# A change to a kernel

A Trainium2 kernel in raw Bass. Each change is traced through the code before it is run; then its result is given, and at the end why.

## The inputs

From the reference program:

~~~python
kernel_name = 'mk_seq_preln_d4_jaxref_r8_3aa8cc'
~~~

The reference program's inputs, by name, type and shape:

~~~text
L0_attn_x: float32 [2, 1024, 128]
L0_attn_gamma_in: float32 [128]
L0_attn_Wq: float32 [128, 1024]
L0_attn_Wk: float32 [128, 1024]
L0_attn_Wv: float32 [128, 1024]
L0_attn_gnn_w: float32 [2, 64, 64]
L0_attn_gnn_b: float32 [2, 64]
L0_attn_lin_w: float32 [64, 64]
L0_attn_lin_b: float32 [64]
L0_attn_Wo: float32 [1024, 128]
L0_attn_gamma_out: float32 [128]
L0_ffn_W1: float32 [128, 512]
L0_ffn_b1: float32 [512]
L0_ffn_quantum_phases: float32 [512]
L0_ffn_quantum_weights_real: float32 [512]
L0_ffn_quantum_weights_imag: float32 [512]
L0_ffn_W2: float32 [512, 128]
L0_ffn_b2: float32 [128]
L1_attn_w_qkv: float32 [192, 128]
L1_attn_w_out: float32 [128, 64]
L1_attn_b_out: float32 [128]
L1_ffn_Wg: float32 [128, 8]
L1_ffn_bg: float32 [8]
L1_ffn_W1: float32 [8, 128, 128]
L1_ffn_b1: float32 [8, 128]
L1_ffn_W2: float32 [8, 128, 128]
L1_ffn_b2: float32 [8, 128]
L2_attn_wg_w: float32 [128, 128]
L2_attn_wg_b: float32 [128]
L2_attn_wq_w: float32 [128, 128]
L2_attn_wq_b: float32 [128]
L2_attn_wk_w: float32 [128, 128]
L2_attn_wk_b: float32 [128]
L2_attn_wv_w: float32 [128, 128]
L2_attn_wv_b: float32 [128]
L2_attn_out_w: float32 [128, 128]
L2_attn_out_b: float32 [128]
L2_ffn_router_w: float32 [8, 128]
L2_ffn_wg: float32 [8, 128, 512]
L2_ffn_wu: float32 [8, 128, 512]
L2_ffn_wd: float32 [8, 512, 128]
L3_attn_W_in: float32 [128, 512]
L3_attn_conv_w: float32 [256, 4]
L3_attn_conv_b: float32 [256]
L3_attn_W_x: float32 [256, 40]
L3_attn_W_dt: float32 [8, 256]
L3_attn_b_dt: float32 [256]
L3_attn_A_log: float32 [256, 16]
L3_attn_D: float32 [256]
L3_attn_W_out: float32 [256, 128]
L3_ffn_gate_w: float32 [8, 128]
L3_ffn_gate_b: float32 [8]
L3_ffn_expert_bias: float32 [8]
L3_ffn_w1: float32 [8, 128, 512]
L3_ffn_b1: float32 [8, 512]
L3_ffn_w2: float32 [8, 512, 128]
L3_ffn_b2: float32 [8, 128]
~~~

## The kernel

This version passes the check below. Parts that the changes do not touch are left out, as marked.

~~~python
from contextlib import ExitStack
import concourse.bass as bass
from concourse import mybir
ALU = mybir.AluOpType
ACT = mybir.ActivationFunctionType
F32 = mybir.dt.float32
F32R = mybir.dt.float32r
BF16 = mybir.dt.bfloat16
I32 = mybir.dt.int32
AX_X = mybir.AxisListType.X
P = 128
NB = 2
SEQ = 1024
TOK = NB * SEQ
TT = TOK // P
ST = SEQ // P
EPS = 1e-5
class Count:
    def __init__(self, sem, start=0):
        self.sem = sem
        self.n = start
    def mark(self, ins, by=1):
        ins.then_inc(self.sem, by)
        self.n = self.n + by
    def then_wait(self, eng, ins):
        self.mark(ins)
        eng.wait_ge(self.sem, self.n)
# ... lines 28 to 32 left out
def ln_stats(dve, step, work, src, tiles, waits=None):
# ... lines 34 to 56 left out
def scope(nc, ctx, name):
    used = []
    def clear():
        nc.clear_and_free_semaphores(used)
        nc.all_engine_barrier()
    ctx.callback(clear)
    def sb(n, shape, dt=F32):
        return ctx.enter_context(nc.sbuf_tensor(f"{name}_{n}", shape, dt))
    def pb(n, shape, dt=F32):
        return ctx.enter_context(nc.psum_tensor(f"{name}_{n}", shape, dt))
    def sem(n):
        used.append(nc.alloc_semaphore(f"{name}_{n}"))
        return used[-1]
    return sb, pb, sem
def prenorm(nc, name, x, xnT, ident, rounds=1, gamma=None, xn_keep=None):
    with ExitStack() as ctx:
        sb, pb, sem = scope(nc, ctx, name)
        xn = xn_keep if xn_keep is not None else sb("xn", [P, TT, P])
        work = ln_work(sb, name, TT)
        bank = [pb(f"turned{n}", [P, 4, P]) for n in range(4)]
        step_done, ve_ready, root_ready = sem("step"), sem("ve_ready"), sem("root_ready")
        xn_ready, turned_ready, kept = sem("xn_ready"), sem("turned_ready"), sem("kept")
        block = ctx.enter_context(nc.Block(no_gpsimd_drain=True))
# ... lines 80 to 97 left out
        def _(act):
            for r in range(rounds):
                act.wait_ge(ve_ready, r + 1)
                act.activation(work["sd"][:, :], work["ve"][:, :], ACT.Sqrt).then_inc(root_ready, 1)
            for g in range(4):
                act.wait_ge(turned_ready, g + 1)
                act.activation(xnT[:, g * 512:(g + 1) * 512], bank[g][:, :, :].rearrange("p a b -> p (a b)"),
                               ACT.Copy, scale=1.0 if gamma is None else gamma).then_inc(kept, 1)
        @block.tensor
        def _(pe):
            for g in range(4):
                for j in range(4):
                    pe.wait_ge(xn_ready, 4 * g + j + 1)
                    mm = pe.transpose(bank[g][:, j, :], xn[:, 4 * g + j, :], ident[:, :])
                mm.then_inc(turned_ready, 1)
HEADS, DH = 16, 64
PAIRS = HEADS // 2
SCALE0 = DH ** -0.5
def l0_attention(nc, d, x, xnT, ident, const):
    with ExitStack() as ctx:
        sb, pb, sem = scope(nc, ctx, "l0a")
# ... lines 119 to 133 left out
        E = sb("E", [P, 2, 36 * P])
# ... lines 135 to 146 left out
        OT = sb("OT", [P, PAIRS, SEQ])
# ... lines 148 to 153 left out
        Y = sb("Y", [P, ST, P])
# ... lines 155 to 160 left out
        const_in, w_in, pool_step = sem("const_in"), sem("w_in"), sem("pool_step")
# ... lines 162 to 176 left out
        dve_step, dve_out, y_ready, y_kept = sem("dve_step"), sem("dve_out"), sem("y_ready"), sem("y_kept")
# ... lines 178 to 190 left out
        block = ctx.enter_context(nc.Block(no_gpsimd_drain=True))
# ... lines 192 to 664 left out
            def keep_out(n, pair, c):
                dve.wait_ge(ot_ready, n * 2 - (1 - c))
                flat = OT[:, :, :].rearrange("p a b -> p (a b)")
                if isinstance(pair, int):
                    dst = OT[:, pair - 1, c * 512:(c + 1) * 512]
                else:
                    dst = flat[:, bass.ds(pair * SEQ + (c * 512 - SEQ), 512)]
                dve.tensor_scalar(dst, prod[:, :], linb[:, :], None, ALU.add).then_inc(ot_kept, 1)
# ... lines 673 to 728 left out
def l0_ffn(nc, d, x, xnT):
    F = d["f0_w1"].shape[1]
    FC = F // P
    with ExitStack() as ctx:
        sb, pb, sem = scope(nc, ctx, "l0f")
        w1, w2 = sb("w1", [P, F]), sb("w2", [P, FC, P])
        vec = sb("vec", [P, 4, FC])
        b2 = sb("b2", [P, P])
# ... lines 737 to 739 left out
        hid = [pb(f"hid{n}", [P, 512]) for n in range(2)]
        outp = [pb(f"outp{n}", [P, 4, P]) for n in range(2)]
        w_in, bias_added = sem("w_in"), sem("bias_added")
        hid_ready, hid_kept, y_ready, sine_done = sem("hid_ready"), sem("hid_kept"), sem("y_ready"), sem("sine_done")
        q_ready, act_ready, out_ready, out_kept = sem("q_ready"), sem("act_ready"), sem("out_ready"), sem("out_kept")
        dve_step, angle_ready, trig_ready = sem("dve_step"), sem("angle_ready"), sem("trig_ready")
        items = [(g, c) for g in range(4) for c in range(FC)]
        block = ctx.enter_context(nc.Block(no_gpsimd_drain=True))
        @block.sync
        def _(sp):
            for dst, src in ((w1, d["f0_w1"]), (vec, d["f0_vec"]), (w2, d["f0_w2"]), (b2, d["f0_b2"].partition_broadcast(P))):
                sp.dma_start(dst[:], src).then_inc(w_in, 16)
        @block.gpsimd
        def _(pool):
            pool.wait_ge(w_in, 64)
            pool.tensor_tensor(x[:, :, :], x[:, :, :], b2[:, :].unsqueeze(1).broadcast_to([P, TT, P]),
                               ALU.add).then_inc(bias_added, 1)
# ... lines 757 to 824 left out
            def down(g):
                if g >= 2:
                    pe.wait_ge(out_kept, g - 1)
                for c in range(FC):
                    pe.wait_ge(act_ready, FC * g + c + 1)
                    for t in range(4):
                        mm = pe.matmul(outp[g % 2][:, t, :], a[:, g % 2, c, t * P:(t + 1) * P], w2[:, c, :],
                                       start=(c == 0 and t == 0), stop=(c == FC - 1), skip_group_check=True)
                mm.then_inc(out_ready, 1)
# ... lines 834 to 841 left out
def l1_attention(nc, d, x, xnT, ident):
    DI = d["a1_out"].shape[0]
    scale = DI ** -0.5
    with ExitStack() as ctx:
        sb, pb, sem = scope(nc, ctx, "l1a")
# ... lines 847 to 850 left out
        E = sb("E", [P, 2, 36 * P])
# ... lines 852 to 857 left out
        w_in, pool_step, dve_step, bf_ready = sem("w_in"), sem("pool_step"), sem("dve_step"), sem("bf_ready")
# ... lines 859 to 869 left out
        block = ctx.enter_context(nc.Block(no_gpsimd_drain=True))
        @block.sync
        def _(sp):
            for dst, src in ((wqkv[:, :], d["a1_qkv"]), (maskf[:, :], d["cmask"]), (wout[0:DI, :], d["a1_out"]),
                             (wout[DI:2 * DI, :], d["a1_out"]), (bout[:, :], d["a1_bout"].partition_broadcast(P))):
                sp.dma_start(dst, src).then_inc(w_in, 16)
        @block.gpsimd
        def _(pool):
            pool.memset(V1[:, :, :, DI:DI + 1], 1.0).then_inc(pool_step, 1)
            pool.wait_ge(pool_step, 1)
            pool.memset(ka[DI:DI + 1, :, :], 1.0).then_inc(pool_step, 1)
            pool.wait_ge(pool_step, 2)
            pool.wait_ge(w_in, 80)
            pool.tensor_tensor(x[:, :, :], x[:, :, :], bout[:, :].unsqueeze(1).broadcast_to([P, TT, P]),
                               ALU.add).then_inc(pool_step, 1)
            for b in range(2):
                for jt in range(ST):
                    pool.wait_ge(exp_done, ST * b + jt + 1)
                    tile = e_tile(b, jt, jt)
                    pool.affine_select(out=tile, in_=tile, compare_op=ALU.is_ge, fill=0.0, base=0,
                                       pattern=[[1, P]], channel_multiplier=-1).then_inc(masked, 1)
# ... lines 891 to 1026 left out
NE = 8
def first_best(dve, step, pick, score, best, rank, prio, shape):
    step.then_wait(dve, dve.tensor_reduce(best, score, AX_X, ALU.max))
    step.then_wait(dve, dve.tensor_tensor(rank, score, spread(best, shape), ALU.is_ge))
    step.then_wait(dve, dve.tensor_tensor(rank, rank, prio, ALU.mult))
    step.then_wait(dve, dve.tensor_reduce(best, rank, AX_X, ALU.max))
    step.then_wait(dve, dve.tensor_tensor(pick, rank, spread(best, shape), ALU.is_equal))
# ... lines 1034 to 1036 left out
        sb, pb, sem = scope(nc, ctx, name)
        wg, b2 = sb("wg", [P, NE]), sb("b2", [NE, P])
        bias = [sb(f"bias{n}", [P, NE]) for n in range(len(bkeys))]
        prio = sb("prio", [P, NE])
        score, rank, best = sb("score", [P, TT, NE]), sb("rank", [P, TT, NE]), sb("best", [P, TT])
        pickT = sb("pickT", [NE, TT, P])
        lg = pb("lg", [P, TT, NE])
        pt = [pb(f"pt{n}", [NE, 4, P]) for n in range(2)]
        bb = [pb(f"bb{n}", [P, 4, P]) for n in range(2)]
        w_in, lg_ready, dve_step, pick_ready = sem("w_in"), sem("lg_ready"), sem("dve_step"), sem("pick_ready")
        pt_ready, pt_kept, bb_ready, bb_added = sem("pt_ready"), sem("pt_kept"), sem("bb_ready"), sem("bb_added")
        block = ctx.enter_context(nc.Block(no_gpsimd_drain=True))
        NW = 16 * (3 + len(bkeys))
        @block.sync
        def _(sp):
            sp.dma_start(wg[:, :], d[wkey]).then_inc(w_in, 16)
            sp.dma_start(b2[:, :], d[b2key]).then_inc(w_in, 16)
            sp.dma_start(prio[:, :], d["prio"].partition_broadcast(P)).then_inc(w_in, 16)
            for t, k in zip(bias, bkeys):
                sp.dma_start(t[:, :], d[k].partition_broadcast(P)).then_inc(w_in, 16)
# ... lines 1057 to 1076 left out
        def _(act):
            for g in range(4):
                act.wait_ge(pt_ready, g + 1)
                act.activation(pickT[:, 4 * g:4 * g + 4, :], pt[g % 2][:, :, :], ACT.Copy).then_inc(pt_kept, 1)
# ... lines 1081 to 1097 left out
def experts_dense(nc, name, kind, d, keys, x, xnT, cw):
    upkeys, b1key, downkey = keys
    NU = len(upkeys)
    F = d[upkeys[0]].shape[1]
    FC = F // P
    with ExitStack() as ctx:
        sb, pb, sem = scope(nc, ctx, name)
        up = [[sb(f"up{j}_{u}", [P, F]) for u in range(NU)] for j in range(2)]
        down = [sb(f"down{j}", [P, FC, P]) for j in range(2)]
        b1 = [sb(f"b1_{j}", [P, FC]) for j in range(2)]
        a = sb("a", [P, 2, FC, 512])
        gate = sb("gate", [P, 2, 512])
        hid = [pb(f"hid{n}", [P, 512]) for n in range(2 * NU)]
        outp = [pb(f"outp{n}", [P, 4, P]) for n in range(2)]
        w_in = [sem("w_in0"), sem("w_in1")]
        hid_ready, gate_done, act_ready = sem("hid_ready"), sem("gate_done"), sem("act_ready")
        out_ready, out_added = sem("out_ready"), sem("out_added")
        per_w = 16 * (NU + 1 + (b1key is not None))
        func = {"gelu": ACT.Gelu, "relu": ACT.Relu, "silu": ACT.Silu}[kind]
        block = ctx.enter_context(nc.Block(no_gpsimd_drain=True))
        @block.sync
        def _(sp):
            def load(e, j):
                for u, k in enumerate(upkeys):
                    sp.dma_start(up[j][u][:, :], d[k][bass.ds(e * P, P), :]).then_inc(w_in[j], 16)
                sp.dma_start(down[j][:, :, :].rearrange("p a b -> p (a b)"), d[downkey][bass.ds(e * P, P), :]).then_inc(w_in[j], 16)
                if b1key is not None:
                    sp.dma_start(b1[j][:, :], d[b1key][bass.ds(e * P, P), :]).then_inc(w_in[j], 16)
            load(0, 0)
            load(1, 1)
            with sp.Fori(0, NE // 2 - 1) as i:
                for j in range(2):
                    sp.wait_ge(out_ready, i * 8 + 4 * (j + 1))
                    load(i * 2 + 2 + j, j)
# ... lines 1132 to 1206 left out
def l2_attention(nc, d, x, xnT, ident):
    NH = 16
    W = 3 * P + 1
    with ExitStack() as ctx:
        sb, pb, sem = scope(nc, ctx, "l2a")
# ... lines 1212 to 1219 left out
        O, OT = sb("O", [P, TT, P]), sb("OT", [P, TT, P])
# ... lines 1221 to 1223 left out
        outp = [pb(f"outp{n}", [P, 4, P]) for n in range(2)]
# ... lines 1225 to 1229 left out
        ot_ready, ot_kept, out_ready, out_added = sem("ot_ready"), sem("ot_kept"), sem("out_ready"), sem("out_added")
        dve_step = sem("dve_step")
        block = ctx.enter_context(nc.Block(no_gpsimd_drain=True))
        @block.sync
        def _(sp):
            for dst, src in ((wkgv, d["a2_wkgv"]), (bkgv, d["a2_bkgv"].partition_broadcast(P)), (wq, d["a2_wq"]),
                             (bq, d["a2_bq"]), (heads, d["heads"]), (wo, d["a2_wo"]), (bo, d["a2_bo"].partition_broadcast(P))):
                sp.dma_start(dst[:], src).then_inc(w_in, 16)
        @block.gpsimd
        def _(pool):
            pool.memset(KGV[:, :, 3 * P:W], 1.0).then_inc(one_set, 1)
            pool.wait_ge(w_in, 7 * 16)
            pool.tensor_tensor(x[:, :, :], x[:, :, :], bo[:, :].unsqueeze(1).broadcast_to([P, TT, P]),
                               ALU.add).then_inc(bo_added, 1)
# ... lines 1244 to 1362 left out
SLOTS = NE * CAP
SJ = SLOTS // P
ROW = P + 2
YROWS = 2 * TOK + SLOTS
def l2_moe(nc, d, x, xnT, ident, norm):
    with ExitStack() as ctx:
        sb, pb, sem = scope(nc, ctx, "moe")
        XR = [sb(f"XR{k}", [P, TT, ROW]) for k in range(2)]
        XS = sb("XS", [P, SJ, ROW])
        idx = sb("idx", [P, 2, TT], I32)
        W = {n: sb("W" + n, [P, NE, 512]) for n in ("g", "u", "d")}
        slots = nc.dram_tensor("moe_slots", (SLOTS + 2 * TOK, ROW), F32, kind="Internal").ap()
        Y = nc.dram_tensor("moe_Y", (YROWS, P), F32, kind="Internal").ap()
        w_in, slots_set, y_set = sem("w_in"), sem("slots_set"), sem("y_set")
# ... lines 1377 to 1379 left out
def route_slots(nc, d, xnT, ident, XR, XS, idx, W, slots, Y, w_in, slots_set, y_set):
    R = P // NE
    DIGITS = 8
    with ExitStack() as ctx:
        sb, pb, sem = scope(nc, ctx, "rt")
        wr, prio = sb("wr", [P, NE]), sb("prio", [P, NE])
# ... lines 1386 to 1388 left out
        prob, rank = sb("prob", [P, TT, NE]), sb("rank", [P, TT, NE])
        picks = sb("picks", [P, 2, TT, NE])
        chosen = sb("chosen", [P, TT, NE])
        best, tot = sb("best", [P, TT]), sb("tot", [P, TT])
        wide = sb("wide", [P, TT, P])
        WR, keep, eq, cum = (sb(n, [P, TOK]) for n in ("WR", "keep", "eq", "cum"))
# ... lines 1395 to 1397 left out
        tokid, dump, base = sb("tokid", [P, TT]), sb("dump", [P, 2, TT]), sb("base", [P, NE])
        kept2, prod2 = sb("kept2", [P, 2, TT, NE]), sb("prod2", [P, 2, TT, NE])
        place, slotf, live = sb("place", [P, 2, TT]), sb("slotf", [P, 2, TT]), sb("live", [P, 2, TT])
        posc = sb("posc", [P, TT, NE])
        lg = pb("lg", [P, TT, NE])
# ... lines 1403 to 1405 left out
        c_in, lg_ready, exp_in, exp_done, wide_ready = (sem(n) for n in ("c_in", "lg_ready", "exp_in", "exp_done", "wide_ready"))
        wt_ready, wr_kept, flag_ready, votes_ready = sem("wt_ready"), sem("wr_kept"), sem("flag_ready"), sem("votes_ready")
        wk_ready, wp_ready, pk_ready, pp_ready = sem("wk_ready"), sem("wp_ready"), sem("pk_ready"), sem("pp_ready")
        dve_step, pool_step = sem("dve_step"), sem("pool_step")
        blank_ready, ids_made = sem("blank_ready"), sem("ids_made")
        block = ctx.enter_context(nc.Block(no_gpsimd_drain=True))
        @block.sync
        def _(sp):
# ... lines 1414 to 1424 left out
            rows = slots[0:SLOTS, :].rearrange("(j p) w -> p j w", p=P)
# ... lines 1426 to 1429 left out
        def _(pool):
# ... lines 1431 to 1434 left out
            step.mark(pool.iota(tokid[:, :], pattern=[[P, TT]], base=0, channel_multiplier=1,
                                allow_small_or_imprecise_dtypes=True))
            step.mark(pool.iota(dump[:, :], pattern=[[P, 2 * TT]], base=SLOTS + 1, channel_multiplier=1,
                                allow_small_or_imprecise_dtypes=True))
            step.mark(pool.iota(base[:, :], pattern=[[CAP, NE]], base=0, channel_multiplier=0,
                                allow_small_or_imprecise_dtypes=True))
# ... lines 1441 to 1443 left out
            pool.iota(XS[:, :, P + 1], pattern=[[P, SJ]], base=2 * TOK, channel_multiplier=1,
                      allow_small_or_imprecise_dtypes=True).then_inc(blank_ready, 1)
# ... lines 1446 to 1470 left out
        def _(act):
            act.wait_ge(exp_in, 1)
            act.activation(prob[:, :, :], prob[:, :, :], ACT.Exp).then_inc(exp_done, 1)
            for g in range(4):
                act.wait_ge(wt_ready, g + 1)
                act.activation(WR[:, g * 512:(g + 1) * 512], wt[g][:, :], ACT.Copy).then_inc(wr_kept, 1)
        @block.vector
        def _(dve):
            step = Count(dve_step)
            shape = [P, TT, NE]
# ... lines 1481 to 1522 left out
            both = [P, 2, TT, NE]
# ... lines 1524 to 1542 left out
def expert_slots(nc, x, ident, XR, XS, idx, W, slots, Y, w_in, slots_set, y_set):
    FC = 4
    with ExitStack() as ctx:
        sb, pb, sem = scope(nc, ctx, "e2")
        XT = sb("XT", [P, SLOTS])
        a = sb("a", [P, 2, FC, CAP])
        gate = sb("gate", [P, 2, CAP])
        eo = sb("eo", [P, SJ, P])
        home = sb("home", [P, SJ], I32)
        back = sb("back", [P, 2, TT, P])
        hid = [pb(f"hid{n}", [P, 512]) for n in range(4)]
        outp = [pb(f"outp{n}", [P, 4, P]) for n in range(4)]
        put, turned, turn_kept, home_set = sem("put"), sem("turned"), sem("turn_kept"), sem("home_set")
        hid_ready, gate_done, act_ready = sem("hid_ready"), sem("gate_done"), sem("act_ready")
        out_ready, down_done, out_kept, sent, added = sem("out_ready"), sem("down_done"), sem("out_kept"), sem("sent"), sem("added")
        rows_in = [sem(f"rows_in{g}") for g in range(SJ // 4)]
        back_in = [sem(f"back_in{g}") for g in range(4)]
        block = ctx.enter_context(nc.Block(no_gpsimd_drain=True))
# ... lines 1561 to 1565 left out
        def _(pool):
            for t in range(TT):
                for k in range(2):
                    pool.indirect_dma_start(slots, bass.IndirectOffsetOnAxis(ap=idx[:, k, t:t + 1], axis=0),
                                            XR[k][:, t, :], None).then_inc(put, 16)
            for j in range(SJ):
                if j == 0:
                    pool.wait_ge(home_set, 1)
                pool.wait_ge(out_kept, j + 1)
                pool.indirect_dma_start(Y, bass.IndirectOffsetOnAxis(ap=home[:, j:j + 1], axis=0),
                                        eo[:, j, :], None).then_inc(sent, 16)
        @block.sync
        def _(sp):
            sp.wait_ge(put, 16 * 2 * TT)
            for g in range(SJ // 4):
                rows = slots[g * 512:(g + 1) * 512, :].rearrange("(j p) w -> p j w", p=P)
                sp.dma_start(XS[:, 4 * g:4 * g + 4, :], rows).then_inc(rows_in[g], 16)
            sp.wait_ge(sent, 16 * SJ)
            for g in range(4):
                for k in range(2):
                    y = Y[k * TOK + g * 512:k * TOK + (g + 1) * 512, :].rearrange("(t p) w -> p t w", p=P)
                    sp.dma_start(back[:, k, 4 * g:4 * g + 4, :], y).then_inc(back_in[g], 16)
        @block.tensor
        def _(pe):
            for g in range(SJ // 4):
                pe.wait_ge(rows_in[g], 16)
                if g >= 4:
                    pe.wait_ge(turn_kept, g - 3)
                for t in range(4):
                    mm = pe.transpose(outp[g % 4][:, t, :], XS[:, 4 * g + t, 0:P], ident[:, :])
                mm.then_inc(turned, 1)
            pe.wait_ge(w_in, 16 * 3 * NE)
            pe.wait_ge(turn_kept, SJ // 4)
            def up(e):
                for c in range(FC):
                    n = e * FC + c
                    wait(pe, act_ready, n - 1)
                    cols = slice(e * CAP, (e + 1) * CAP)
                    pe.matmul(hid[n % 2 * 2][:, 0:CAP], W["g"][:, e, c * P:(c + 1) * P], XT[:, cols], start=True, stop=True)
                    pe.matmul(hid[n % 2 * 2 + 1][:, 0:CAP], W["u"][:, e, c * P:(c + 1) * P], XT[:, cols],
                              start=True, stop=True).then_inc(hid_ready, 1)
            def down(e):
                pe.wait_ge(act_ready, (e + 1) * FC)
                for j, s0, s1 in tiles_of(e):
                    if s0 == j * P and j >= 4:
                        pe.wait_ge(out_kept, j - 3)
                    r = slice(s0 - j * P, s1 - j * P)
                    for c in range(FC):
                        mm = pe.matmul(outp[j % 4][r, 0, :], a[:, e % 2, c, s0 - e * CAP:s1 - e * CAP],
                                       W["d"][:, e, c * P:(c + 1) * P], start=(c == 0), stop=(c == FC - 1),
                                       skip_group_check=True)
                    if s1 == (j + 1) * P:
                        mm.then_inc(out_ready, 1)
                if s1 < (j + 1) * P:
                    mm.then_inc(down_done, 1)
            for e in range(NE):
                up(e)
                if e:
                    down(e - 1)
            down(NE - 1)
        @block.scalar
        def _(act):
            for g in range(SJ // 4):
                act.wait_ge(turned, g + 1)
                act.activation(XT[:, g * 512:(g + 1) * 512], outp[g % 4][:, :, :].rearrange("p a b -> p (a b)"),
                               ACT.Copy).then_inc(turn_kept, 1)
            for n in range(NE * FC):
                act.wait_ge(hid_ready, n + 1)
                wait(act, act_ready, n - 1)
                act.activation(gate[:, n % 2, :], hid[n % 2 * 2][:, 0:CAP], ACT.Silu).then_inc(gate_done, 1)
        @block.vector
        def _(dve):
            for g in range(SJ // 4):
                dve.wait_ge(rows_in[g], 16)
            dve.tensor_copy(home[:, :], XS[:, :, P + 1]).then_inc(home_set, 1)
            def mult(e):
                for c in range(FC):
                    n = e * FC + c
                    dve.wait_ge(gate_done, n + 1)
                    if e >= 2 and c == 0:
                        if e % 2:
                            dve.wait_ge(out_ready, (e - 1) * CAP // P)
                        else:
                            dve.wait_ge(down_done, e // 2)
                    dve.tensor_tensor(a[:, e % 2, c, :], gate[:, n % 2, :], hid[n % 2 * 2 + 1][:, 0:CAP],
                                      ALU.mult).then_inc(act_ready, 1)
            def weigh(e):
                for j in range(SJ):
                    if done_by[j] == e:
                        dve.wait_ge(out_ready, j + 1)
                        dve.tensor_scalar(eo[:, j, :], outp[j % 4][:, 0, :], XS[:, j, P:P + 1], None, ALU.mult).then_inc(out_kept, 1)
            for e in range(NE):
                mult(e)
                if e:
                    weigh(e - 1)
            weigh(NE - 1)
            for g in range(4):
                s = x[:, 4 * g:4 * g + 4, :]
                dve.wait_ge(back_in[g], 32)
                for k in range(2):
# ... lines 1666 to 1671 stand in the diff
    NS = d["m_alog"].shape[1]
    RK = d["m_wdt"].shape[0]
    KC = d["m_conv"].shape[1]
    PAD = KC - 1
    with ExitStack() as ctx:
        sb, pb, sem = scope(nc, ctx, "mx")
        win = sb("win", [P, 2 * DI])
        conv, convb = sb("conv", [P, HALF, KC]), sb("convb", [P, HALF])
        wdt8, wbc = sb("wdt8", [P, HALF, RK]), sb("wbc", [P, HALF, 2 * NS])
# ... lines 1681 to 1685 left out
        XI = sb("XI", [P, HALF, NB, PAD + SEQ])
        XC, SZ, DT = (sb(n, [P, HALF, TOK]) for n in ("XC", "SZ", "DT"))
        V, Ex = sb("V", [P, TOK]), sb("Ex", [P, TOK])
        dt8 = sb("dt8", [RK, TOK])
        bc, rest = sb("bc", [96, TOK], BF16), sb("rest", [32, TOK])
        dBu, hst = sb("dBu", [P, 3, SEQ]), sb("hst", [P, 3, SEQ])
        BB, CC = sb("BB", [P, 3, SEQ]), sb("CC", [P, 2, SEQ])
        Bp, Cp = pb("Bp", [P, SEQ]), pb("Cp", [P, SEQ])
        dA, ysum = pb("dA", [P, SEQ]), pb("ysum", [P, SEQ])
        work = [Bp, Cp, ysum, dA]
        outp = [Bp, Cp]
# ... lines 1697 to 1704 left out
        a_exp, a_ready, du_ready, dve_step = sem("a_exp"), sem("a_ready"), sem("du_ready"), sem("dve_step")
# ... lines 1706 to 1709 left out
        out_ready, out_added, bc_ready, ysum_ready = sem("out_ready"), sem("out_added"), sem("bc_ready"), sem("ysum_ready")
        block = ctx.enter_context(nc.Block(no_gpsimd_drain=True))
# ... lines 1712 to 1718 left out
        def _(sp):
            for dst, k in loads:
                sp.dma_start(dst[:], d[k]).then_inc(w_in, 16)
        @block.tensor
        def _(pe):
            pe.wait_ge(w_in, NW)
            items = [(p, h, b) for p in range(2) for h in range(HALF) for b in range(NB)]
            for n, (p, h, b) in enumerate(items):
                if n >= 4:
                    pe.wait_ge(proj_kept, n - 3)
                for c in range(2):
                    mm = pe.matmul(work[n % 4][:, c * 512:(c + 1) * 512], win[:, p * DI + h * P:p * DI + (h + 1) * P],
                                   xnT[:, b * SEQ + c * 512:b * SEQ + (c + 1) * 512], start=True, stop=True)
# ... lines 1732 to 1751 left out
            def rows(out, r, b, ready):
# ... lines 1753 to 1799 left out
        def _(act):
# ... lines 1801 to 1817 left out
            for h in range(HALF):
                if h:
                    act.wait_ge(dt_ready, h)
                for b in range(NB):
                    act.wait_ge(step_ready, NB * h + b + 1)
                    act.activation(Ex[:, b * SEQ:(b + 1) * SEQ], work[NB * h + b][:, :], ACT.Abs,
                                   bias=bdt[:, h:h + 1]).then_inc(abs_ready, 1)
                    act.activation(V[:, b * SEQ:(b + 1) * SEQ], work[NB * h + b][:, :], ACT.Identity,
                                   bias=bdt[:, h:h + 1]).then_inc(v_kept, 1)
# ... lines 1827 to 1878 left out
        def _(dve):
# ... lines 1880 to 1883 left out
            for n, (h, b) in enumerate((h, b) for h in range(HALF) for b in range(NB)):
# ... lines 1885 to 1887 left out
                for k in range(1, KC):
                    ins = dve.scalar_tensor_tensor(s, XI[:, h, b, k:k + SEQ], conv[:, h, k:k + 1], s, ALU.mult, ALU.add)
# ... lines 1890 to 1897 left out
            for b in range(NB):
                c = slice(b * SEQ, (b + 1) * SEQ)
                step.then_wait(dve, dve.tensor_copy(bc[0:32, c], rest[:, c]))
                step.then_wait(dve, dve.tensor_tensor(rest[:, c], rest[:, c], bc[0:32, c], ALU.subtract))
                step.then_wait(dve, dve.tensor_copy(bc[32:64, c], rest[:, c]))
                step.then_wait(dve, dve.tensor_copy(bc[64:96, c], bc[32:64, c]))
                step.then_wait(dve, dve.tensor_tensor(rest[:, c], rest[:, c], bc[32:64, c], ALU.subtract))
                ins = dve.tensor_copy(bc[64:96, c], rest[:, c])
                if b == NB - 1:
                    ins.then_inc(bc_ready, 1)
                else:
                    step.then_wait(dve, ins)
            dve.wait_ge(a_exp, 1)
            dve.tensor_scalar(A[:, :, :], A[:, :, :], -1.0, None, ALU.mult).then_inc(a_ready, 1)
            for h in range(HALF):
# ... lines 1913 to 1916 left out
                step.then_wait(dve, dve.tensor_scalar(hst[:, 0:2, :].rearrange("p a b -> p (a b)"), Ex[:, :], 1.0, 1.0, ALU.add, ALU.subtract))
                step.then_wait(dve, dve.tensor_tensor(Ex[:, :], Ex[:, :], hst[:, 0:2, :].rearrange("p a b -> p (a b)"), ALU.subtract))
# ... lines 1919 to 1951 left out
            for b in range(NB):
                for g in range(2):
                    dve.wait_ge(out_ready, NB * b + g + 1)
                    s = x[:, b * ST + 4 * g:b * ST + 4 * g + 4, :]
                    dve.tensor_tensor(s, outp[b][:, g * 512:(g + 1) * 512].rearrange("p (t w) -> p t w", t=4), s,
                                      ALU.add).then_inc(y_ready, 1)
def more_layouts(a, out):
    import numpy as np
    def chunks(w):
        return w.reshape(-1, P, w.shape[-1]).transpose(1, 0, 2)
    def experts(w):
        e, r, c = w.shape
# ... lines 1964 to 1976 left out
    kgv = ("wk", "wg", "wv")
# ... lines 1978 to 1982 left out
    for n in ("wg", "wu", "wd"):
        out["f2_" + n] = experts(a["L2_ffn_" + n])
    out["m_win"], out["m_conv"], out["m_wdt"] = a["L3_attn_W_in"], a["L3_attn_conv_w"], a["L3_attn_W_dt"]
    out["m_conv3"] = chunks(a["L3_attn_conv_w"])
    for n, k in (("convb", "conv_b"), ("bdt", "b_dt"), ("D", "D")):
        out["m_" + n] = a["L3_attn_" + k].reshape(-1, P).T
    rk = a["L3_attn_W_dt"].shape[0]
    out["m_wx_dt"], out["m_wx_bc"] = chunks(a["L3_attn_W_x"][:, :rk]), chunks(a["L3_attn_W_x"][:, rk:])
    out["m_alog"], out["m_alog3"] = a["L3_attn_A_log"], chunks(a["L3_attn_A_log"])
    out["m_wout"] = chunks(a["L3_attn_W_out"])
    out["f3_wg"] = a["L3_ffn_gate_w"].T
# ... lines 1994 to 2001 stand in the diff
    out["pickrow"] = (i[:, None] == 16 * np.arange(NE)[None]).astype(f)
    dig = (i[:, None] % 16) << (28 - 4 * np.arange(8))[None]
    dig[:, 0] = np.minimum(i % 16, 7) << 28
    out["digits"] = dig.astype(np.int32)
    out["sel32"] = (np.arange(96)[:, None] % 32 == np.arange(32)[None]).astype(f)
def program(nc, d, out, upto=99, start=0):
    with ExitStack() as ctx:
        sb, pb, sem = scope(nc, ctx, "main")
        x = sb("x", [P, TT, P])
        xnT = sb("xnT", [P, TOK])
# ... lines 2012 to 2018 stand in the diff
                sp.dma_start(ident[:, :], d["eye"]).then_inc(first_in, 16)
                sp.dma_start(gin[:, :], d["gin"]).then_inc(first_in, 16)
                for t in range(4):
                    sp.dma_start(x[:, 4 * t:4 * t + 4, :], d["x"][:, 4 * t:4 * t + 4, :]).then_inc(first_in, 16)
                sp.wait_ge(first_in, 6 * 16)
        def layer(n, name, f, **k):
            if start <= n < upto:
                prenorm(nc, "n" + name, x, xnT, ident, **k)
                f()
        layer(0, "0", lambda: l0_attention(nc, d, x, xnT, ident, None), rounds=2, gamma=gin[:, :])
        layer(1, "1", lambda: l0_ffn(nc, d, x, xnT))
        layer(2, "2", lambda: l1_attention(nc, d, x, xnT, ident))
        def l1_ffn():
            gate_top1(nc, "g1", d, ("f1_wg", ("f1_bg",), "f1_b2"), x, xnT, ident, pick)
# ... lines 2033 to 2052 stand in the diff
    out = {}
    out["x"] = a["L0_attn_x"].reshape(TT, P, P).transpose(1, 0, 2)
    wq, wk, wv = (a["L0_attn_" + n].reshape(P, PAIRS, P) for n in ("Wq", "Wk", "Wv"))
    out["wqkv"] = np.stack([wq, wk, wv], 2).transpose(1, 0, 2, 3).reshape(PAIRS * P, 3 * P)
    out["wo"] = a["L0_attn_Wo"].reshape(PAIRS, P, P).transpose(1, 0, 2)
    out["gnn_w"], out["gnn_bc"] = a["L0_attn_gnn_w"], a["L0_attn_gnn_b"].reshape(-1, DH, 1)
    out["lin_w"], out["lin_b"] = a["L0_attn_lin_w"], a["L0_attn_lin_b"].reshape(DH, 1)
    out["gin"], out["gout"] = a["L0_attn_gamma_in"].reshape(P, 1), a["L0_attn_gamma_out"].reshape(1, P)
    more_layouts(a, out)
# ... lines 2062 to 2064 left out
def kernel(**inputs):
# ... lines 2066 to 2070 left out
    d = {n: nc.dram_tensor(f"in_{n}", v.shape, mybir.dt.from_np(v.dtype), kind="ExternalInput").ap()
         for n, v in arrays.items()}
    out = nc.dram_tensor("out_x", (P, TT, P), F32, kind="ExternalOutput").ap()
# ... lines 2074 to 2077 left out
~~~

## The check

Each version is built for the chip and then run in the instruction-level simulator with its race detector on. The run must end, and the outputs must be finite and agree with the reference within bounds. A version can fail by a data race, a semaphore race, a deadlock, NaN or inf, wrong values, a read of memory that it has not written, or a refusal by the build. The simulator fills memory that was never written with NaN and refuses most reads of bytes that still belong to an earlier tile. The race detector takes semaphore waits and drains, with what follows from them, as order. Queue order serves between TensorE's matmuls and transposes, except in the row-tile case below; on another engine it does not order a compute instruction's write after an earlier compute instruction's read, whatever the distance. It also counts as data races, when nothing orders them, two engines on one PSUM bank and 32-partition quadrant, reads included; two matmuls from different row tiles of one tiling mode into one bank and quadrant; and two Pool instructions in which different Q7 cores both read or both write the same 16 partitions, the cores being counted from each operand's start partition. A wait on an engine's compute instruction covers its earlier compute instructions. Most reads of SBUF or PSUM bytes last written under another tensor's name are refused, padding included.

## Change 1, to the kernel above

~~~diff
--- before.py
+++ after.py
@@ -1666,6 +1666,283 @@
                     if k:
                         dve.wait_ge(added, 2 * g + 1)
                     dve.tensor_tensor(s, s, back[:, k, 4 * g:4 * g + 4, :], ALU.add).then_inc(added, 1)
+TJ = (TOK + NE * (P - 1)) // P
+F3 = 4
+def l3_moe(nc, d, x, xnT, ident, out, norm):
+    with ExitStack() as ctx:
+        sb, pb, sem = scope(nc, ctx, "me3")
+        XR = sb("XR", [P, TT, ROW])
+        XS = sb("XS", [P, TJ, ROW])
+        idx = sb("idx", [P, TT], I32)
+        eid = sb("eid", [P, TJ], I32)
+        pick = sb("pick", [P, TT, NE])
+        b1t = sb("b1t", [P, F3, TJ])
+        W1, W2 = sb("W1", [P, NE * 512]), sb("W2", [P, NE * 512])
+        b2 = sb("b2", [NE, P])
+        slots = nc.dram_tensor("me3_slots", (TJ * P, ROW), F32, kind="Internal").ap()
+        Y = nc.dram_tensor("me3_Y", (TOK + TJ * P, P), F32, kind="Internal").ap()
+        w1_in, w2_in, slots_set = sem("w1_in"), sem("w2_in"), sem("slots_set")
+        norm(XR[:, :, 0:P])
+        gate_slots(nc, d, xnT, ident, XR, XS, idx, eid, pick, b1t, W1, W2, b2, slots, w1_in, w2_in, slots_set)
+        expert_tiles(nc, x, ident, XR, XS, idx, eid, pick, b1t, W1, W2, b2, slots, Y, w1_in, w2_in, out)
+def gate_slots(nc, d, xnT, ident, XR, XS, idx, eid, pick, b1t, W1, W2, b2, slots, w1_in, w2_in, slots_set):
+    with ExitStack() as ctx:
+        sb, pb, sem = scope(nc, ctx, "g3")
+        wg, prio, before = sb("wg", [P, NE]), sb("prio", [P, NE]), sb("before", [P, P])
+        bias = [sb(f"bias{n}", [P, NE]) for n in range(2)]
+        b1 = sb("b1", [NE, F3 * P])
+        ones = sb("ones", [P, P])
+        score, rank, best = sb("score", [P, TT, NE]), sb("rank", [P, TT, NE]), sb("best", [P, TT])
+        tot, cum, keepon = sb("tot", [P, NE, TT]), sb("cum", [P, NE, TT]), sb("keepon", [P, NE, TT])
+        counti, tilesf, tcum, base = sb("counti", [P, NE], I32), sb("tilesf", [P, NE]), sb("tcum", [P, NE]), sb("base", [P, NE])
+        place, slotf = sb("place", [P, TT, NE]), sb("slotf", [P, TT])
+        tileno, after, eidf = sb("tileno", [P, TJ]), sb("after", [P, TJ, NE]), sb("eidf", [P, TJ])
+        own, hot = sb("own", [NE, 1]), sb("hot", [NE, TJ])
+        lg, pre, all_ = pb("lg", [P, TT, NE]), pb("pre", [P, TT * NE]), pb("all", [P, TT, NE])
+        bt = pb("bt", [P, F3, TJ])
+        c_in, lg_ready, pick_ready, pre_ready, all_ready = sem("c_in"), sem("lg_ready"), sem("pick_ready"), sem("pre_ready"), sem("all_ready")
+        hot_ready, bt_ready, bt_kept = sem("hot_ready"), sem("bt_ready"), sem("bt_kept")
+        dve_step, pool_step, ids_made, blank_ready = sem("dve_step"), sem("pool_step"), sem("ids_made"), sem("blank_ready")
+        block = ctx.enter_context(nc.Block(no_gpsimd_drain=True))
+        @block.sync
+        def _(sp):
+            for dst, src in ((wg, d["f3_wg"]), (prio, d["prio"].partition_broadcast(P)), (before, d["before"]),
+                             (bias[0], d["f3_bg"].partition_broadcast(P)), (bias[1], d["f3_be"].partition_broadcast(P)),
+                             (b1, d["f3_b1row"]), (b2, d["f3_b2"])):
+                sp.dma_start(dst[:], src).then_inc(c_in, 16)
+            for e in range(NE):
+                sp.dma_start(W1[:, e * 512:(e + 1) * 512], d["f3_w1"][e * P:(e + 1) * P, :]).then_inc(w1_in, 16)
+            for e in range(NE):
+                sp.dma_start(W2[:, e * 512:(e + 1) * 512], d["f3_w2"][e * P:(e + 1) * P, :]).then_inc(w2_in, 16)
+            sp.wait_ge(blank_ready, 1)
+            sp.dma_start(slots.rearrange("(j p) w -> p j w", p=P), XS[:, :, :]).then_inc(slots_set, 16)
+            sp.wait_ge(slots_set, 16)
+        @block.gpsimd
+        def _(pool):
+            step = Count(pool_step)
+            step.mark(pool.memset(ones[:, :], 1.0))
+            step.mark(pool.memset(keepon[:, :, :], 1.0))
+            step.mark(pool.iota(tileno[:, :], pattern=[[1, TJ]], base=0, channel_multiplier=0,
+                                allow_small_or_imprecise_dtypes=True))
+            step.mark(pool.iota(own[:, :], pattern=[[0, 1]], base=0, channel_multiplier=1,
+                                allow_small_or_imprecise_dtypes=True))
+            pool.wait_ge(pool_step, step.n)
+            step.mark(pool.memset(keepon[:, :, 0:1], 0.0))
+            step.mark(pool.memset(XS[:, :, :], 0.0))
+            pool.iota(XR[:, :, P + 1], pattern=[[P, TT]], base=0, channel_multiplier=1,
+                      allow_small_or_imprecise_dtypes=True).then_inc(ids_made, 1)
+            pool.wait_ge(pool_step, step.n)
+            pool.iota(XS[:, :, P + 1], pattern=[[P, TJ]], base=TOK, channel_multiplier=1,
+                      allow_small_or_imprecise_dtypes=True).then_inc(blank_ready, 1)
+            pool.wait_ge(ids_made, 1)
+        @block.tensor
+        def _(pe):
+            pe.wait_ge(c_in, 7 * 16)
+            for t in range(TT):
+                mm = pe.matmul(lg[:, t, :], xnT[:, t * P:(t + 1) * P], wg[:, :], start=True, stop=True)
+            mm.then_inc(lg_ready, 1)
+            pe.wait_ge(pool_step, 6)
+            pe.wait_ge(pick_ready, 1)
+            flat = pick[:, :, :].rearrange("p t e -> p (t e)")
+            pe.matmul(all_[:, :, :].rearrange("p t e -> p (t e)"), ones[:, :], flat, start=True, stop=True).then_inc(all_ready, 1)
+            pe.matmul(pre[:, :], before[:, :], flat, start=True, stop=True).then_inc(pre_ready, 1)
+            pe.wait_ge(hot_ready, 1)
+            for c in range(F3):
+                mm = pe.matmul(bt[:, c, :], b1[:, c * P:(c + 1) * P], hot[:, :], start=True, stop=True)
+            mm.then_inc(bt_ready, 1)
+        @block.scalar
+        def _(act):
+            act.wait_ge(bt_ready, 1)
+            act.activation(b1t[:, :, :], bt[:, :, :], ACT.Copy).then_inc(bt_kept, 1)
+            act.wait_ge(bt_kept, 1)
+        @block.vector
+        def _(dve):
+            step = Count(dve_step)
+            shape = [P, TT, NE]
+            dve.wait_ge(c_in, 7 * 16)
+            dve.wait_ge(lg_ready, 1)
+            src = lg
+            for t in bias:
+                step.then_wait(dve, dve.tensor_tensor(score[:, :, :], src[:, :, :],
+                                                      t[:, :].unsqueeze(1).broadcast_to(shape), ALU.add))
+                src = score
+            first_best(dve, step, pick[:, :, :], score[:, :, :], best[:, :], rank[:, :, :],
+                       prio[:, :].unsqueeze(1).broadcast_to(shape), shape)
+            dve.engine_nop().then_inc(pick_ready, 1)
+            dve.wait_ge(pool_step, 6)
+            dve.wait_ge(all_ready, 1)
+            step.then_wait(dve, dve.tensor_copy(tot[:, :, :], all_[:, :, :].rearrange("p t e -> p e t")))
+            step.then_wait(dve, dve.tensor_tensor_scan(cum[:, :, :].rearrange("p e t -> p (e t)"),
+                                                       keepon[:, :, :].rearrange("p e t -> p (e t)"),
+                                                       tot[:, :, :].rearrange("p e t -> p (e t)"), 0.0, ALU.mult, ALU.add))
+            step.then_wait(dve, dve.tensor_scalar(counti[:, :], cum[:, :, TT - 1], float(P - 1), None, ALU.add))
+            step.then_wait(dve, dve.tensor_scalar(counti[:, :], counti[:, :], 7, None, ALU.arith_shift_right))
+            step.then_wait(dve, dve.tensor_copy(tilesf[:, :], counti[:, :]))
+            step.then_wait(dve, dve.tensor_tensor_scan(tcum[:, :], ones[:, 0:NE], tilesf[:, :], 0.0, ALU.mult, ALU.add))
+            step.mark(dve.tensor_tensor(base[:, :], tcum[:, :], tilesf[:, :], ALU.subtract))
+            both = [P, TJ, NE]
+            step.mark(dve.tensor_tensor(after[:, :, :], tileno[:, :].unsqueeze(2).broadcast_to(both),
+                                        tcum[:, :].unsqueeze(1).broadcast_to(both), ALU.is_ge))
+            step.mark(dve.tensor_tensor(cum[:, :, :], cum[:, :, :], tot[:, :, :], ALU.subtract))
+            dve.wait_ge(step.sem, step.n)
+            step.mark(dve.tensor_reduce(eidf[:, :], after[:, :, :], AX_X, ALU.add))
+            dve.wait_ge(pre_ready, 1)
+            step.then_wait(dve, dve.tensor_tensor(place[:, :, :], pre[:, :].rearrange("p (t e) -> p t e", e=NE),
+                                                  cum[:, :, :].rearrange("p e t -> p t e"), ALU.add))
+            step.mark(dve.scalar_tensor_tensor(place[:, :, :], base[:, :].unsqueeze(1).broadcast_to(shape), float(P),
+                                               place[:, :, :], ALU.mult, ALU.add))
+            step.mark(dve.tensor_scalar(eidf[:, :], eidf[:, :], float(NE - 1), None, ALU.min))
+            dve.wait_ge(step.sem, step.n)
+            step.mark(dve.tensor_tensor(place[:, :, :], place[:, :, :], pick[:, :, :], ALU.mult))
+            dve.tensor_scalar(hot[:, :], eidf[0:NE, :], own[:, :], None, ALU.is_equal).then_inc(hot_ready, 1)
+            step.mark(dve.tensor_copy(eid[:, :], eidf[:, :]))
+            dve.wait_ge(step.sem, step.n)
+            step.then_wait(dve, dve.tensor_reduce(slotf[:, :], place[:, :, :], AX_X, ALU.add))
+            step.then_wait(dve, dve.tensor_copy(idx[:, :], slotf[:, :]))
+def expert_tiles(nc, x, ident, XR, XS, idx, eid, pick, b1t, W1, W2, b2, slots, Y, w1_in, w2_in, out):
+    GROUPS = [(j, min(j + 4, TJ)) for j in range(0, TJ, 4)]
+    NG = len(GROUPS)
+    with ExitStack() as ctx:
+        sb, pb, sem = scope(nc, ctx, "e3")
+        XT = sb("XT", [P, TJ * P])
+        w1s = sb("w1s", [P, 2, 512])
+        a = sb("a", [P, 2, F3, P])
+        eo = sb("eo", [P, TJ, P])
+        home = sb("home", [P, TJ], I32)
+        back = sb("back", [P, TT, P])
+        pickT = sb("pickT", [NE, TT, P])
+        bank = [pb(f"bank{n}", [P, 4, P]) for n in range(4)]
+        hid = [pb(f"hid{n}", [P, F3, P]) for n in range(2)]
+        outp = [pb(f"outp{n}", [P, P]) for n in range(2)]
+        put, turned, turn_kept, home_set = sem("put"), sem("turned"), sem("turn_kept"), sem("home_set")
+        pt_ready, pt_kept, bb_ready, bb_added = sem("pt_ready"), sem("pt_kept"), sem("bb_ready"), sem("bb_added")
+        w1_set, hid_ready, low_done, high_done = sem("w1_set"), sem("hid_ready"), sem("low_done"), sem("high_done")
+        out_ready, out_kept, sent, added, stored = sem("out_ready"), sem("out_kept"), sem("sent"), sem("added"), sem("stored")
+        rows_in = [sem(f"rows_in{g}") for g in range(NG)]
+        back_in = [sem(f"back_in{g}") for g in range(4)]
+        block = ctx.enter_context(nc.Block(no_gpsimd_drain=True))
+        @block.gpsimd
+        def _(pool):
+            for t in range(TT):
+                pool.indirect_dma_start(slots, bass.IndirectOffsetOnAxis(ap=idx[:, t:t + 1], axis=0),
+                                        XR[:, t, :], None).then_inc(put, 16)
+            pool.wait_ge(home_set, 1)
+            for j in range(TJ):
+                pool.wait_ge(out_kept, j + 1)
+                pool.indirect_dma_start(Y, bass.IndirectOffsetOnAxis(ap=home[:, j:j + 1], axis=0),
+                                        eo[:, j, :], None).then_inc(sent, 16)
+        @block.sync
+        def _(sp):
+            sp.wait_ge(put, 16 * TT)
+            for g, (j0, j1) in enumerate(GROUPS):
+                rows = slots[j0 * P:j1 * P, :].rearrange("(j p) w -> p j w", p=P)
+                sp.dma_start(XS[:, j0:j1, :], rows).then_inc(rows_in[g], 16)
+            sp.wait_ge(sent, 16 * TJ)
+            for g in range(4):
+                y = Y[g * 512:(g + 1) * 512, :].rearrange("(t p) w -> p t w", p=P)
+                sp.dma_start(back[:, 4 * g:4 * g + 4, :], y).then_inc(back_in[g], 16)
+            for g in range(4):
+                sp.wait_ge(added, g + 1)
+                sp.dma_start(out[:, 4 * g:4 * g + 4, :], x[:, 4 * g:4 * g + 4, :]).then_inc(stored, 16)
+            sp.wait_ge(stored, 4 * 16)
+        @block.tensor
+        def _(pe):
+            for g in range(4):
+                for t in range(4):
+                    mm = pe.transpose(bank[g % 2][0:NE, t, :], pick[:, 4 * g + t, :], ident[:, :])
+                mm.then_inc(pt_ready, 1)
+                pe.wait_ge(pt_kept, g + 1)
+                if g >= 2:
+                    pe.wait_ge(bb_added, g - 1)
+                for t in range(4):
+                    mm = pe.matmul(bank[2 + g % 2][:, t, :], pickT[:, 4 * g + t, :], b2[:, :], start=True, stop=True)
+                mm.then_inc(bb_ready, 1)
+            pe.wait_ge(bb_added, 4)
+            which = [pe.value_load(eid[0:1, j:j + 1], min_val=0, max_val=NE - 1) for j in range(TJ)]
+            for g, (j0, j1) in enumerate(GROUPS):
+                pe.wait_ge(rows_in[g], 16)
+                if g >= 4:
+                    pe.wait_ge(turn_kept, g - 3)
+                for j in range(j0, j1):
+                    mm = pe.transpose(bank[g % 4][:, j - j0, :], XS[:, j, 0:P], ident[:, :])
+                mm.then_inc(turned, 1)
+            pe.wait_ge(w2_in, 16 * NE)
+            pe.wait_ge(turn_kept, NG)
+            def up(j):
+                if j >= 2:
+                    pe.wait_ge(low_done, j - 1)
+                    pe.wait_ge(high_done, j - 1)
+                pe.wait_ge(w1_set, j + 1)
+                for c in range(F3):
+                    mm = pe.matmul(hid[j % 2][:, c, :], w1s[:, j % 2, c * P:(c + 1) * P],
+                                   XT[:, j * P:(j + 1) * P], start=True, stop=True)
+                mm.then_inc(hid_ready, 1)
+            def down(j):
+                if j >= 2:
+                    pe.wait_ge(out_kept, j - 1)
+                pe.wait_ge(low_done, j + 1)
+                pe.wait_ge(high_done, j + 1)
+                for c in range(F3):
+                    mm = pe.matmul(outp[j % 2][:, :], a[:, j % 2, c, :], W2[:, bass.ds(which[j] * 512 + c * P, P)],
+                                   start=(c == 0), stop=(c == F3 - 1))
+                mm.then_inc(out_ready, 1)
+            for j in range(TJ):
+                up(j)
+                if j:
+                    down(j - 1)
+            down(TJ - 1)
+        @block.scalar
+        def _(act):
+            for g in range(4):
+                act.wait_ge(pt_ready, g + 1)
+                act.activation(pickT[:, 4 * g:4 * g + 4, :], bank[g % 2][0:NE, :, :], ACT.Copy).then_inc(pt_kept, 1)
+            for g, (j0, j1) in enumerate(GROUPS):
+                act.wait_ge(turned, g + 1)
+                act.activation(XT[:, j0 * P:j1 * P], bank[g % 4][:, 0:j1 - j0, :].rearrange("p a b -> p (a b)"),
+                               ACT.Copy).then_inc(turn_kept, 1)
+            for j in range(TJ):
+                act.wait_ge(hid_ready, j + 1)
+                if j >= 2:
+                    act.wait_ge(out_ready, j - 1)
+                for c in range(2):
+                    ins = act.activation(a[:, j % 2, c, :], hid[j % 2][:, c, :], ACT.Relu, bias=b1t[:, c, j:j + 1])
+                ins.then_inc(low_done, 1)
+        @block.vector
+        def _(dve):
+            for g in range(4):
+                dve.wait_ge(bb_ready, g + 1)
+                s = x[:, 4 * g:4 * g + 4, :]
+                dve.tensor_tensor(s, bank[2 + g % 2][:, :, :], s, ALU.add).then_inc(bb_added, 1)
+            which = [dve.value_load(eid[0:1, j:j + 1], min_val=0, max_val=NE - 1) for j in range(TJ)]
+            dve.wait_ge(w1_in, 16 * NE)
+            def fetch(j):
+                if j >= 2:
+                    dve.wait_ge(hid_ready, j - 1)
+                dve.tensor_copy(w1s[:, j % 2, :], W1[:, bass.ds(which[j] * 512, 512)]).then_inc(w1_set, 1)
+            fetch(0)
+            fetch(1)
+            for g in range(NG):
+                dve.wait_ge(rows_in[g], 16)
+            dve.tensor_copy(home[:, :], XS[:, :, P + 1]).then_inc(home_set, 1)
+            def keep_out(j):
+                dve.wait_ge(out_ready, j + 1)
+                dve.tensor_copy(eo[:, j, :], outp[j % 2][:, :]).then_inc(out_kept, 1)
+            for j in range(TJ):
+                dve.wait_ge(low_done, j + 1)
+                if j >= 2:
+                    dve.wait_ge(out_ready, j - 1)
+                for c in range(2, F3):
+                    ins = dve.tensor_scalar(a[:, j % 2, c, :], hid[j % 2][:, c, :], b1t[:, c, j:j + 1], 0.0, ALU.add, ALU.max)
+                ins.then_inc(high_done, 1)
+                if j + 2 < TJ:
+                    fetch(j + 2)
+                if j:
+                    keep_out(j - 1)
+            keep_out(TJ - 1)
+            for g in range(4):
+                dve.wait_ge(back_in[g], 16)
+                s = x[:, 4 * g:4 * g + 4, :]
+                dve.tensor_tensor(s, s, back[:, 4 * g:4 * g + 4, :], ALU.add).then_inc(added, 1)
 def l3_mixer(nc, d, x, xnT, ident):
     DI = d["m_conv"].shape[0]
     HALF = DI // P
@@ -1994,8 +2271,10 @@
     out["f3_bg"], out["f3_be"] = a["L3_ffn_gate_b"].reshape(1, NE), a["L3_ffn_expert_bias"].reshape(1, NE)
     out["f3_w1"], out["f3_w2"], out["f3_b2"] = experts(a["L3_ffn_w1"]), experts(a["L3_ffn_w2"]), a["L3_ffn_b2"]
     out["f3_b1"] = experts(a["L3_ffn_b1"][:, :, None])
+    out["f3_b1row"] = a["L3_ffn_b1"]
     i = np.arange(P)
     f = np.float32
+    out["before"] = (i[:, None] < i[None]).astype(f)
     out["heads"] = np.concatenate([i[:, None] // 8 == i[None] // 8, i[:, None] // 8 == np.arange(16)[None]], 1).astype(f)
     out["prio"] = np.arange(NE, 0, -1).reshape(1, NE).astype(f)
     out["same16"] = (i[:, None] // 16 == i[None] // 16).astype(f)
@@ -2012,7 +2291,7 @@
         ident = sb("ident", [P, P])
         gin = sb("gin", [P, 1])
         pick = sb("pick", [P, TT, NE])
-        first_in, out_done = sem("first_in"), sem("out_done")
+        first_in = sem("first_in")
         with nc.Block(no_gpsimd_drain=True) as block:
             @block.sync
             def _(sp):
@@ -2033,20 +2312,11 @@
             experts_dense(nc, "e1", "gelu", d, (("f1_w1",), "f1_b1", "f1_w2"), x, xnT, pick)
         def l2_ffn():
             l2_moe(nc, d, x, xnT, ident, lambda keep: prenorm(nc, "n5", x, xnT, ident, xn_keep=keep))
-        def l3_ffn():
-            gate_top1(nc, "g3", d, ("f3_wg", ("f3_bg", "f3_be"), "f3_b2"), x, xnT, ident, pick)
-            experts_dense(nc, "e3", "relu", d, (("f3_w1",), "f3_b1", "f3_w2"), x, xnT, pick)
         layer(3, "3", l1_ffn)
         layer(4, "4", lambda: l2_attention(nc, d, x, xnT, ident))
         l2_ffn()
         layer(6, "6", lambda: l3_mixer(nc, d, x, xnT, ident))
-        layer(7, "7", l3_ffn)
-        with nc.Block(no_gpsimd_drain=True) as block:
-            @block.sync
-            def _(sp):
-                for t in range(4):
-                    sp.dma_start(out[:, 4 * t:4 * t + 4, :], x[:, 4 * t:4 * t + 4, :]).then_inc(out_done, 16)
-                sp.wait_ge(out_done, 4 * 16)
+        l3_moe(nc, d, x, xnT, ident, out, lambda keep: prenorm(nc, "n7", x, xnT, ident, xn_keep=keep))
 def layouts(inputs):
     import numpy as np
     a = {k: np.ascontiguousarray(np.asarray(v)) for k, v in inputs.items()}
~~~

### Trace

1. Hunks in order.
- Hunk 1 adds `l3_moe`, `gate_slots` and `expert_tiles`. `TJ` = (2048+1016)//128 = 23, `ROW` = 130. New SBUF: `XR`, `XS`, `idx`, `eid`, `pick`, `b1t`, `W1`, `W2`, `b2`, `XT`, `w1s`, `a`, `eo`, `home`, `back`, `pickT`. DRAM: `slots` [2944,130], `Y` [4992,128]. PSUM: `lg`, `pre`, `all_`, `bt`, then `bank[0..3]`, `hid[0..1]`, `outp[0..1]`. All semaphores are new.
- Hunk 2 adds the host arrays `f3_b1row` and `before`.
- Hunk 3 drops `out_done`.
- Hunk 4 removes `l3_ffn` and the final store block with its `out_done` wait; `l3_moe` stores and waits `stored >= 64`.

2. Who writes the bytes of `XR` that the scatter reads? The source is `XR[:, t, :]`, columns 0..129.
- Columns 0..127: `norm(XR[:, :, 0:P])`, as `xn_keep` of `prenorm`.
- Column 129: `pool.iota(XR[:, :, P + 1], ...)`.
- Column 128: `gate_slots` has `pool.memset(XS[:, :, :], 0.0)`, which names `XS`. No memset, copy or DMA in `l3_moe`, `gate_slots` or `expert_tiles` names `XR[:, :, P]`, and all three are printed whole. `prenorm` receives only the 0:P view.

In `l2_moe` column P carries the weight read by `XS[:, j, P:P + 1]`; the new layer kept the row width and dropped the weight. The first `pool.indirect_dma_start(slots, ..., XR[:, t, :], None)`, t = 0, reads 4 bytes per partition at byte 512 of the row that were never written under the name `me3_XR`. The space was used by freed tensors of earlier scopes (`mx`, `moe` and others), so the bytes are another tensor's or unwritten. The check refuses such a read, padding included, on every schedule. Were the read not refused, the bytes would travel to column 128 of `slots` and `XS`, which no compute instruction reads.

3. What runs earlier: Pool in `gate_slots`. Four marks give `pool_step` = 4, and the wait on 4 orders `memset(keepon[:, :, 0:1])` after the full memset. The wait on 6 orders the `XS` iota after the `XS` memset. Do neighbours without a wait form the Pool core race? The rule needs different cores on the same 16 partitions, counted from each operand's start partition. Every operand here starts at partition 0, `own` [8,1] included, so core k keeps the same partitions throughout. `blank_ready` follows both `XS` writes, and the Sync DMA to `slots` waits on it, then on `slots_set >= 16`.

4. TensorE in `gate_slots`. `c_in` gets seven DMAs, 112 = `7 * 16`, a full count. `lg`, `pre`, `all_` are 512 bytes per partition and `bt` is 4·23·4 = 368. Do they share a bank? The `psum_tensor` placement is not printed, so each pair of engines is tested as if they did. `lg` is read before `pick_ready`. VectorE reads `all_` after `all_ready >= 1`, while the `pre` matmul, issued after that increment's matmul, can still be writing: a collision if `pre` and `all_` share a bank, harmless otherwise. The passing scopes give no printed placement, so this stays open as a possible race. `bt` is written after `hot_ready`, whose instruction follows the `pre` read through `step.then_wait`.

5. `dve.engine_nop().then_inc(pick_ready, 1)`. The Trainium skill, "PSUM — Partial Sum Buffer", warns that an increment on a trailing nop is no completion signal. Here the last line of `first_best` is a `then_wait` on the write of `pick`, so the nop issues after that write completed. Closed by that wait.

6. VectorE marks. `base`, `after` and `cum -= tot` are marked without waits; the last earlier read of `cum`, `cum[:, :, TT - 1]`, was a `then_wait`. The `eidf` reduce is covered by the next `then_wait`. `place` add, scalar_tensor_tensor, mult and reduce each have a wait on `step.n` between them. `hot` reads `eidf[0:8]` and `own`, both starting at partition 0, after the `min` was waited on. Counts are integers, so count+127 converts exactly to int32; shift 7 gives the ceiling: 0→0, 1→1, 128→1, 129→2. Whether the builder accepts `arith_shift_right` with the immediate 7, or the four-dimensional-free broadcast scalar_tensor_tensor with `pre` absent, is not shown; correction, its patterns are [P,16,8], three dims, both inputs in SBUF from partition 0. The sum of tiles is at most 23, so the largest slot is 2943.

7. PSUM banks in `expert_tiles`. `bank` 4 × 2 KiB, `hid` 2 × 2 KiB, `outp` 2 × 512 bytes: at most 8 banks. If both `outp` share one bank, `down(j)` writing `outp[j%2]` could meet `keep_out(j-1)`; placement again unseen. `bank[g%2]` reuse at g = 2: `pt_kept >= 2` was waited in g = 1. `bank[2+g%2]` at g = 2 waits `bb_added >= 1`, g = 3 waits 2. The row transposes follow `bb_added >= 4` and `pt_kept >= 4`. GROUPS are (0,4)…(20,23), NG = 6; g = 4 waits `turn_kept >= 1`, g = 5 waits 2.

8. Do ScalarE and VectorE read `hid[j%2]` together? VectorE waits `low_done >= j+1`, so it reads after ScalarE finishes tile j. ScalarE's next read of that bank, j+2, needs `hid_ready >= j+3`, and `up(j+2)` waits `high_done >= j+1`. The two never overlap.

9. Deadlock walk. TensorE: up0, up1, down0, up2, down1, … up22, down21, down22. up0 and up1 need `w1_set` 1, 2 from `fetch(0)`, `fetch(1)`. VectorE j = 0: `high_done` 1, `fetch(2)` waits `hid_ready >= 1`, met. j = 1: `fetch(3)`, `keep_out(0)` waits `out_ready >= 1` from down0, which needs low and high 1. j = 10: waits `out_ready >= 9`; down8 precedes up10. down(j) needs `out_kept >= j-1`, given by `keep_out(j-2)` in trip j-1. j = 22 ends with `keep_out(21)`, `keep_out(22)`. `sent` reaches 368 = 16·23. No cycle appears.

10. `Y` and `home`. Live rows carry token t·128+p; blank rows carry 2048+j·128+p, at most 4991, inside `Y` and unique. Every token has one slot, so rows 0..2047 are written before `back` loads, ordered by `sent`. The `x` adds via `bb_added` precede the final adds through the chain `bb_added >= 4`, TensorE, `out_ready`.

11. Build risks. Each of TensorE and VectorE holds 23 `value_load` registers; TensorE reads `W2` at a register offset as the moving operand. On register limits the Trainium skill does not say. SBUF per partition: `l3_moe` about 56 KiB, `expert_tiles` about 48 KiB, main about 18 KiB, far below 208 KiB.

12. Weighing. The unwritten column 128 of `XR` is read on every schedule by the first DMA of `expert_tiles`, and the printed code shows no writer. A build refusal over registers or the shift would come earlier but rests on unseen builder behaviour; the bank sharing of step 4 is only possible. The forecast is a refused read of memory not written under `XR`.

Verdict before the run: it reads memory that it has not written, or goes out of bounds (chance of passing: 8 in 100).

### Result

The version read memory that it had not written, or went out of bounds.

~~~text
RuntimeError: Attempt to read data for sbuf tensor me3_XR (id: 234) accessed memory that's potentially conflicting with
  - mx_win (line 64, 
~~~

## Trying a fix

Step 2 found it: `me3_XR` (id: 234) is scattered with column 128 unwritten. The message names old tensor `mx_win`, and is cut after "line 64,". A repair must write `XR[:, :, P:P + 1]` before `put`; Pool's `ids_made` wait can cover that.

~~~diff
--- before.py
+++ after.py
@@ -1730,4 +1730,5 @@
             step.mark(pool.memset(keepon[:, :, 0:1], 0.0))
             step.mark(pool.memset(XS[:, :, :], 0.0))
+            pool.memset(XR[:, :, P:P + 1], 0.0).then_inc(ids_made, 1)
             pool.iota(XR[:, :, P + 1], pattern=[[P, TT]], base=0, channel_multiplier=1,
                       allow_small_or_imprecise_dtypes=True).then_inc(ids_made, 1)
@@ -1735,5 +1736,5 @@
             pool.iota(XS[:, :, P + 1], pattern=[[P, TJ]], base=TOK, channel_multiplier=1,
                       allow_small_or_imprecise_dtypes=True).then_inc(blank_ready, 1)
-            pool.wait_ge(ids_made, 1)
+            pool.wait_ge(ids_made, 2)
         @block.tensor
         def _(pe):
~~~

With the memset, columns 0 to 129 of every `XR` row have a writer, and `ids_made` reaches 2 before Pool leaves the block. `pool_step` keeps its count of 6, no space is added, and both Pool operands start at partition 0. The remaining risk is a hidden PSUM race: `pre` against `all_`, or the two `outp` tensors, if small PSUM tensors share a bank. A pass is somewhat likelier than not. Chance of passing: 60 in 100.

The patched version passed the check.

The pass confirms the unwritten column and that one memset suffices; the patched version was not run on a chip. The patch gives the column a writer and so quiets the check, without giving up an overlap or part of the change: `ids_made` is waited on by Pool alone, and the wait for 2 covers both the memset and the iota. The PSUM race in the forecast did not appear. No other unwritten column shows in the printed lines.

## Why change 1 failed

The deciding rule is the check's: most reads of SBUF or PSUM bytes last written under another tensor's name are refused, padding included. Before the change there was no `me3_XR`: `layer(7, "7", l3_ffn)` went through `gate_top1` and `experts_dense`.

By the code only the checker objects: the column is copied to `slots` and `XS`, whose compute readers take `0:P` and `P + 1`, so no result depends on the zero (not run on a chip).

The trace in hindsight. Step 2 decided it, by the right cause. It relied on the view passed to `prenorm`, whose writes are left out. Step 1's list of new SBUF omits the tensors of `gate_slots`, such as `wg`, `ones` and `cum`; the result does not turn on them.

Step 11 is off in its sums: "`l3_moe` about 56 KiB" is 54,596 bytes, 53.3 KiB; "about 48" and "about 18" are 47.1 and 17.0 KiB. The conclusion stands.

The version built, which settles the doubts on `arith_shift_right` and the 23 `value_load` registers (steps 6 and 11). Steps 4 and 7 rested on unprinted PSUM placement; the patched version keeps the same `pre`, `all_` and `outp` accesses and raised no race in the simulator.

To carry over. When a routine is adapted from another and keeps its row width while dropping a field, list the writer of every column that a whole-row DMA reads, under that tensor's own name. A padding column that nothing consumes still needs a write before the simulator accepts a whole-row DMA's read of it.
